# Selective scan, dynamic convolution, DFT, sedenion and MLP layers on images

A Trainium2 kernel in raw Bass, and a series of changes to it. Each change is traced through the code, then its result is given.

Each stage is a dict of per-engine generators that yield due values between groups of instructions; `merged` interleaves generators by lowest due value, and `together` builds one program per engine from the stages it is given. The first layer runs over `NT` = 6 pieces of `TT` = 384 tokens: `prepare` projects and convolves a piece into `mem.u`, `mem.delta` and `mem.du`, `scan` runs the state recurrence and sums into three PSUM banks, and `finish` applies LayerNorm, the gate and the output projection. Due values fix only the order of instructions on one engine. Between engines, and between dependent instructions on one engine other than matmuls that follow each other on the tensor engine, order comes from semaphores taken from two pools of 78 used in turn. `in_sequence` separates stages with a drain on every engine and a shared count.

## The inputs

The reference program's inputs, by name, type and shape:

~~~text
x: float32 [8, 192, 48, 48]
L0_conv_in_proj_w: float32 [768, 192]
L0_conv_conv_w: float32 [384, 1, 3, 3]
L0_conv_conv_b: float32 [384]
L0_conv_x_proj_w: float32 [44, 384]
L0_conv_dt_proj_w: float32 [384, 12]
L0_conv_dt_proj_b: float32 [384]
L0_conv_A_log: float32 [384, 16]
L0_conv_D_param: float32 [384]
L0_conv_ln_g: float32 [384]
L0_conv_ln_b: float32 [384]
L0_conv_out_proj_w: float32 [192, 384]
L0_conv_fuse_w: float32 [192, 192, 1, 1]
L0_conv_fuse_b: float32 [192]
L1_conv_w1: float32 [48, 192]
L1_conv_gamma: float32 [48]
L1_conv_beta: float32 [48]
L1_conv_running_mean: float32 [48]
L1_conv_running_var: float32 [48]
L1_conv_w2: float32 [1728, 48]
L1_conv_b2: float32 [1728]
L1_conv_bias: float32 [192]
L2_conv_fc1_w: float32 [16, 2]
L2_conv_fc1_b: float32 [16]
L2_conv_fc2_w: float32 [2, 16]
L2_conv_fc2_b: float32 [2]
L2_conv_mlp1_w: float32 [768, 192]
L2_conv_mlp1_b: float32 [768]
L2_conv_mlp2_w: float32 [192, 768]
L2_conv_mlp2_b: float32 [192]
L2_conv_n1_g: float32 [192]
L2_conv_n1_b: float32 [192]
L2_conv_n2_g: float32 [192]
L2_conv_n2_b: float32 [192]
L3_conv_norm1_g: float32 [192]
L3_conv_norm1_b: float32 [192]
L3_conv_w_sed: float32 [16, 192, 192]
L3_conv_proj_w: float32 [192, 192]
L3_conv_proj_b: float32 [192]
L3_conv_norm2_g: float32 [192]
L3_conv_norm2_b: float32 [192]
L3_conv_fc1_w: float32 [192, 768]
L3_conv_fc1_b: float32 [768]
L3_conv_fc2_w: float32 [768, 192]
L3_conv_fc2_b: float32 [192]
~~~

## The kernel

This version passes the check below. Parts that the changes do not touch are left out, as marked.

~~~python
from contextlib import ExitStack
import numpy as np
import concourse.bass as bass
from concourse import mybir
F32 = mybir.dt.float32
ALU = mybir.AluOpType
ACT = mybir.ActivationFunctionType
AXX = mybir.AxisListType.X
H = W = 48
L = H * W
C = 192
CH = 96
DI = 384
ND = DI // 128
NS = 16
R = 12
FF = 768
NF = FF // 128
Q = 384
TR = 8
TT = TR * W
NT = H // TR
WH = 24
KH = 25
GRP = 6
HID = 16
PAIR = 23 * C // 12
WIN = 4
NW = (H // WIN) * (W // WIN)
EPS = 1e-5
def merged(programs):
    heads = []
    for n, p in enumerate(programs):
        due = next(p, None)
        if due is not None:
            heads.append((due, n, p))
    while heads:
        due, n, p = min(heads, key=lambda h: h[:2])
        heads.remove((due, n, p))
        yield due
        due_next = next(p, None)
        if due_next is not None:
            heads.append((max(due, due_next), n, p))
# ... lines 44 to 47 left out
    def __init__(self, sem):
        self.sem, self.n = sem, 0
# ... lines 50 to 85 left out
class Core:
    POOL = 78
    def __init__(self, nc, ctx, d):
        self.nc, self.ctx, self.d = nc, ctx, d
        self.pools = [[ctx.enter_context(nc.semaphore(f"pool{p}_{n}")) for n in range(self.POOL)] for p in range(2)]
        self.parity = 0
        self.used = 0
    def sb(self, name, shape):
        return self.ctx.enter_context(self.nc.sbuf_tensor(name, shape, F32))
    def sems(self, n):
        self.used += n
        return self.pools[self.parity][self.used - n:self.used]
    def in_sequence(self, shares, *stages):
# ... lines 99 to 101 left out
        def program(name):
            def steps(eng):
                for n, st in enumerate(stages):
                    if name in st:
                        for due in st[name](eng):
                            yield starts[n] + (starts[n + 1] - starts[n]) * due
                    if n + 1 < len(stages):
                        yield starts[n + 1]
                        eng.drain().then_inc(through, 1)
                        eng.wait_ge(through, len(names) * (n + 1))
            return steps
        return {name: program(name) for name in names}
    def together(self, *stages):
        other = [s.num for s in self.pools[1 - self.parity]]
        with self.nc.Block() as block:
            @block.sync
            def _(sp):
                sp.sem_clear(range(other[0], other[-1] + 1))
                in_turn([st["sync"](sp) for st in stages if "sync" in st])
            @block.tensor
            def _(pe):
                in_turn([st["tensor"](pe) for st in stages if "tensor" in st])
            @block.vector
            def _(dve):
                in_turn([st["vector"](dve) for st in stages if "vector" in st])
            @block.scalar
            def _(act):
                in_turn([st["scalar"](act) for st in stages if "scalar" in st])
            @block.gpsimd
            def _(pool):
                in_turn([st["gpsimd"](pool) for st in stages if "gpsimd" in st])
        self.parity ^= 1
        self.used = 0
    def even(self):
        if self.parity:
            self.together()
LOADS = dict(w_in=[96, 2, 768], conv_w=[128, ND * 9], vec384=[128, 5, ND], a_log=[128, ND * NS],
# ... lines 139 to 142 left out
CONV_B, D_PAR, LN_G, LN_B, DT_B = range(5)
N1G, N1B, M2B, PROJ_B, F2B = range(5)
N2G, N2B, L3N1G, L3N1B, L3N2G, L3N2B = range(6)
FIRST = ("w_in", "conv_w", "vec384", "a_log", "w_xp", "w_dt", "ident")
def setup_layer_0(k):
    nc, d = k.nc, k.d
    loaded, built, a_exp, a_done = k.sems(4)
    def sync(sp):
# ... lines 151 to 154 left out
        sp.wait_ge(loaded, 16 * len(FIRST))
    def gpsimd(pool):
        yield 0
        nc.gpsimd.memset(k.ones[:], 1.0 / DI).then_inc(built, 1)
        nc.gpsimd.memset(k.eps[:], EPS).then_inc(built, 1)
    def scalar(act):
        yield .9
        act.wait_ge(loaded, 16 * len(FIRST))
        nc.scalar.activation(k.A[:], k.t["a_log"][:], ACT.Exp).then_inc(a_exp, 1)
    def vector(dve):
        yield .95
        dve.wait_ge(a_exp, 1)
        nc.vector.tensor_scalar(k.A[:], k.A[:], -1.0, None, ALU.mult).then_inc(a_done, 1)
    return dict(sync=sync, gpsimd=gpsimd, scalar=scalar, vector=vector)
def setup_weights(k):
    nc, d = k.nc, k.d
    loaded, tmp_s, mm, rooted, b_mm = k.sems(5)
    late = ("out_w", "fuse_w", "fc1w", "col", "back")
    ar = k.arena
    out_w = ar[0:96, 0:768].rearrange("p (a n) -> p a n", a=2)
# ... lines 175 to 188 left out
    def scalar(act):
        yield .5
        act.wait_ge(loaded, 16 * n_load)
        nc.scalar.activation(k.bn_r[:], k.t["bn"][:, 3:4], ACT.Sqrt, bias=k.eps[0:48, :]).then_inc(rooted, 1)
    def vector(dve):
        own = Tally(tmp_s)
# ... lines 195 to 226 left out
    def tensor(pe):
        yield .5
        pe.wait_ge(loaded, 16 * n_load)
        for m in range(ND):
            for kc in range(2):
                last = nc.tensor.matmul(k.P[:, m, 0:C], out_w[:, kc, m * 128:m * 128 + 128], fuse_w[:, kc, :],
                                        start=kc == 0, stop=kc == 1)
            last.then_inc(mm, 1)
        for w, b, at in (("m1", N2B, 0), ("f1", L3N2B, 8)):
            for m in range(NF):
                for kc in range(2):
                    last = nc.tensor.matmul(k.P[:, 4, at + m:at + m + 1], k.t[w][:, kc, m * 128:m * 128 + 128],
                                            k.t["lnv"][:, b, kc:kc + 1], start=kc == 0, stop=kc == 1)
        last.then_inc(b_mm, 1)
    return dict(sync=sync, scalar=scalar, vector=vector, tensor=tensor)
def setup_sedenion(k):
# ... lines 243 to 259 left out
    def vector(dve):
# ... lines 261 to 272 left out
        yield .35
        nc.vector.tensor_scalar(ws2, ws, -2.0, None, ALU.mult).then_inc(w_ready, 1)
        path = (ws, ws2, ws, ws2, ws)
        for n in range(4):
# ... lines 277 to 284 left out
        yield .92
        nc.vector.tensor_scalar(ws, ws, 1.0 / 16, None, ALU.mult).then_inc(w_ready, 1)
    def tensor(pe):
        for mo in range(2):
            for j in range(16):
                yield .25
                if mo == 0 and j == 0:
                    pe.wait_ge(loaded, 16)
                for kc in range(2):
                    last = nc.tensor.matmul(k.P[0:96, 3, mo * 16 + j:mo * 16 + j + 1], ws[:, kc, j, mo * 96:mo * 96 + 96],
                                            k.t["lnv"][:, L3N1B, kc:kc + 1], start=kc == 0, stop=kc == 1)
        last.then_inc(b_mm, 1)
    return dict(sync=sync, vector=vector, tensor=tensor)
class PieceMemory:
    def __init__(self, loads_ahead, **parts):
        self.loads_ahead = loads_ahead
        self.x, self.u, self.delta, self.du, self.bc, self.banks = (parts[n] for n in ("x", "u", "delta", "du", "bc", "banks"))
        self.y, self.rstd, self.sz, self.tot, self.fo = (parts[n] for n in ("y", "rstd", "sz", "tot", "fo"))
        self.next = None
def prepare(k, b, j, mem):
    nc, v = k.nc, k.t["vec384"]
    (loaded, kept_rows, border, in_mm, copied, conv, u_done, xp_mm, xp_done, dt_mm, soft, bc_out,
     delta) = k.sems(13)
    at = 1 if j == 0 else 2
    row0 = 0 if j == 0 else TR * j + 1
    rows = min(TR * j + TR + 1, H) - row0
    n_tok = rows * W
    off = (row0 - TR * j) * W
    bank = mem.banks
    dt_bank = [bank[(m + 1) % 3] for m in range(ND)]
    def sync(sp):
        if mem.loads_ahead == 0 or j == 0:
            yield 0
            load_piece(k, sp, b, j, mem, loaded)
        yield .6
        sp.wait_ge(xp_done, 1)
        sp.dma_start(mem.bc, k.xp[R:R + 2 * NS, :]).then_inc(bc_out, 16)
        yield 1
        sp.wait_ge(bc_out, 16)
    def gpsimd(pool):
        yield 0
        if j == 0:
            nc.gpsimd.memset(k.xin[:, :, 0, 1:W + 1], 0.0).then_inc(border, 1)
            nc.gpsimd.memset(k.xin[:, :, :, 0], 0.0).then_inc(border, 1)
            nc.gpsimd.memset(k.xin[:, :, :, W + 1], 0.0).then_inc(border, 1)
            nc.gpsimd.memset(k.state[:], 0.0).then_inc(border, 1)
        else:
            nc.gpsimd.tensor_copy(k.xin[:, :, 0:2, :], k.xin[:, :, TR:TR + 2, :]).then_inc(kept_rows, 1)
            if j == NT - 1:
                pool.wait_ge(kept_rows, 1)
                nc.gpsimd.memset(k.xin[:, :, TR + 1, :], 0.0).then_inc(border, 1)
    def tensor(pe):
        yield .02
        if mem.loads_ahead == 0 or j == 0:
            pe.wait_ge(loaded, 16)
        for m in range(ND):
            for kc in range(2):
                last = nc.tensor.matmul(bank[m][:, 0:n_tok], k.t["w_in"][:, kc, m * 128:m * 128 + 128],
                                        mem.x[:, kc, off:off + n_tok], start=kc == 0, stop=kc == 1)
            last.then_inc(in_mm, 1)
        yield .6
        for m in range(ND):
            pe.wait_ge(copied, m + 1)
            pe.wait_ge(u_done, m + 1)
            last = nc.tensor.matmul(bank[0][0:R + 2 * NS, 0:TT], k.t["w_xp"][:, m, :], mem.u[:, m, :],
                                    start=m == 0, stop=m == ND - 1)
        last.then_inc(xp_mm, 1)
        yield .65
        pe.wait_ge(xp_done, 1)
        for m in range(ND):
            nc.tensor.matmul(dt_bank[m][:, 0:TT], k.t["w_dt"][:, m * 128:m * 128 + 128], k.xp[0:R, :],
                             start=True, stop=True).then_inc(dt_mm, 1)
    def scalar(act):
        for m in range(ND):
            yield .05 + .02 * m
            act.wait_ge(in_mm, m + 1)
            if m == 0 and j > 0:
                act.wait_ge(kept_rows, 1)
            if m == 0 and j == 0:
                act.wait_ge(border, 3)
            nc.scalar.activation(k.xin[:, m, at:at + rows, 1:W + 1],
                                 bank[m][:, 0:n_tok].rearrange("p (r c) -> p r c", c=W), ACT.Copy).then_inc(copied, 1)
        for m in range(ND):
            yield .55 + .01 * m
            act.wait_ge(conv, 8 * ND + m + 1)
            nc.scalar.activation(mem.u[:, m, :], mem.u[:, m, :], ACT.Silu).then_inc(u_done, 1)
        yield .62
        act.wait_ge(xp_mm, 1)
        nc.scalar.activation(k.xp[:], bank[0][0:R + 2 * NS, 0:TT], ACT.Copy).then_inc(xp_done, 1)
        for m in range(ND):
            yield .68 + .02 * m
            act.wait_ge(dt_mm, m + 1)
            nc.scalar.activation(mem.delta[:, m, :], dt_bank[m][:, 0:TT], ACT.Abs, bias=v[:, DT_B, m:m + 1]).then_inc(soft, 1)
        yield .75
        act.wait_ge(soft, ND)
        nc.scalar.activation(mem.delta, mem.delta, ACT.Exp, scale=-1.0).then_inc(soft, 1)
        act.wait_ge(soft, ND + 1)
        nc.scalar.activation(mem.delta, mem.delta, ACT.Ln, bias=1.0).then_inc(soft, 1)
    def vector(dve):
        for tap in range(9):
            dy, dx = divmod(tap, 3)
            for m in range(ND):
                yield .12 + .4 * tap / 9 + .01 * m
                src = k.xin[:, m, dy:dy + TR, dx:dx + W]
                acc = mem.u[:, m, :].rearrange("p (r c) -> p r c", c=W)
                wt = k.t["conv_w"][:, m * 9 + tap:m * 9 + tap + 1]
                if tap == 0:
                    dve.wait_ge(copied, m + 1)
                    if m == 0 and j in (0, NT - 1):
                        dve.wait_ge(border, 4 if j == 0 else 1)
                    nc.vector.tensor_scalar(acc, src, wt, v[:, CONV_B, m:m + 1], ALU.mult, ALU.add).then_inc(conv, 1)
                else:
                    dve.wait_ge(conv, (tap - 1) * ND + m + 1)
                    nc.vector.scalar_tensor_tensor(acc, src, wt, acc, ALU.mult, ALU.add).then_inc(conv, 1)
        for m in range(ND):
            yield .7 + .02 * m
            dve.wait_ge(soft, m + 1)
            nc.vector.tensor_scalar(mem.du[:, m, :], dt_bank[m][:, 0:TT], v[:, DT_B, m:m + 1], None, ALU.add).then_inc(delta, 1)
        yield .9
        dve.wait_ge(delta, ND)
        dve.wait_ge(soft, ND + 2)
        nc.vector.scalar_tensor_tensor(mem.delta, mem.du, 0.0, mem.delta, ALU.max, ALU.add).then_inc(delta, 1)
        dve.wait_ge(delta, ND + 1)
        dve.wait_ge(u_done, ND)
        nc.vector.tensor_tensor(mem.du, mem.delta, mem.u, ALU.mult).then_inc(delta, 1)
    return dict(sync=sync, gpsimd=gpsimd, tensor=tensor, scalar=scalar, vector=vector)
def load_piece(k, sp, b, j, mem, loaded):
# ... lines 412 to 414 left out
def scan(k, b, j, mem):
    nc = k.nc
    loaded, bc_even, bc_odd, decay, inp, scanned, kept, times_c, added, summed = k.sems(10)
    N = NS // 2 * ND
    DG = 2
    END = N + 2.0
    bc_in = (bc_even, bc_odd)
    def sync(sp):
        for p in range(NS // 2):
# ... lines 424 to 426 left out
            src = mem.bc.rearrange("(a s) n -> a s n", a=2)[:, 2 * p:2 * p + 2, :].unsqueeze(0)
            sp.dma_start(k.bc[:, p % 2, :, :, :], src.to_broadcast([128, 2, 2, TT])).then_inc(bc_in[p % 2], 16)
            if p == 2 and mem.loads_ahead and j + 1 < NT:
                load_piece(k, sp, b, j + 1, mem.next, loaded)
# ... lines 431 to 433 left out
    def scalar(act):
        for g in range(0, N, DG):
# ... lines 436 to 438 left out
            for n in range(g, g + DG):
                p, m = divmod(n, ND)
                for sub in range(2):
                    at = m * NS + 2 * p + sub
                    nc.scalar.activation(k.a[:, n % (2 * ND), sub, :], mem.delta[:, m, :], ACT.Exp,
                                         scale=k.A[:, at:at + 1]).then_inc(decay, 1)
    def vector(dve):
        def pair_sum(n):
            dve.wait_ge(times_c, n + 1)
            nc.vector.tensor_tensor(k.hw[:, n % 3, 0, :], k.hw[:, n % 3, 0, :], k.hw[:, n % 3, 1, :], ALU.add).then_inc(added, 1)
        for n in range(N):
            yield n / END
# ... lines 451 to 455 left out
            nc.vector.tensor_tensor(k.hw[:, n % 3, :, :], mem.du[:, m, :].unsqueeze(1).to_broadcast([128, 2, TT]),
                                    k.bc[:, p % 2, 0, :, :], ALU.mult).then_inc(inp, 1)
            dve.wait_ge(inp, n + 1)
            for sub in range(2):
                dve.wait_ge(decay, 2 * n + sub + 1)
                at = m * NS + 2 * p + sub
                nc.vector.tensor_tensor_scan(k.hw[:, n % 3, sub, :], k.a[:, n % (2 * ND), sub, :], k.hw[:, n % 3, sub, :],
                                             k.state[:, at:at + 1], ALU.mult, ALU.add).then_inc(scanned, 1)
            if n >= 1:
                yield (n + .2) / END
                pair_sum(n - 1)
        yield (N + .2) / END
        pair_sum(N - 1)
    def gpsimd(pool):
        for n in range(N):
            yield (n + .1) / END
            p, m = divmod(n, ND)
            if m == 0:
                pool.wait_ge(bc_in[p % 2], 16 * (p // 2 + 1))
            pool.wait_ge(scanned, 2 * n + 2)
            nc.gpsimd.tensor_copy(k.state[:, m * NS + 2 * p:m * NS + 2 * p + 2], k.hw[:, n % 3, :, TT - 1]).then_inc(kept, 1)
            pool.wait_ge(kept, n + 1)
            nc.gpsimd.tensor_tensor(k.hw[:, n % 3, :, :], k.hw[:, n % 3, :, :], k.bc[:, p % 2, 1, :, :],
                                    ALU.mult).then_inc(times_c, 1)
    def tensor(pe):
        for n in range(N):
            yield (n + 1.5) / END
            p, m = divmod(n, ND)
            pe.wait_ge(added, n + 1)
            nc.tensor.matmul(mem.banks[m][:, 0:TT], k.t["ident"][:], k.hw[:, n % 3, 0, :],
                             start=p == 0, stop=p == NS // 2 - 1).then_inc(summed, 1)
    return dict(sync=sync, gpsimd=gpsimd, tensor=tensor, scalar=scalar, vector=vector)
def finish(k, j, mem):
# ... lines 489 to 494 left out
    def vector(dve):
        for m in range(ND):
            yield .01 * m
            nc.vector.scalar_tensor_tensor(y3[:, m, :], mem.u[:, m, :], v[:, D_PAR, m:m + 1], mem.banks[m][:, 0:TT],
                                           ALU.mult, ALU.add).then_inc(y_done, 1)
        yield .05
        dve.wait_ge(y_done, ND)
        nc.vector.tensor_tensor(tot, y3[:, 0, :], y3[:, 1, :], ALU.add).then_inc(ysum, 1)
        dve.wait_ge(ysum, 1)
        nc.vector.tensor_tensor(tot, tot, y3[:, 2, :], ALU.add).then_inc(ysum, 1)
        for m in range(ND):
            yield .2 + .02 * m
            dve.wait_ge(mean_mm, 1)
            nc.vector.tensor_tensor(y3[:, m, :], y3[:, m, :], mem.banks[0][:, 0:TT], ALU.subtract).then_inc(cent, 1)
        yield .4
        dve.wait_ge(sq, ND)
        nc.vector.tensor_tensor(tot, mem.delta[:, 0, :], mem.delta[:, 1, :], ALU.add).then_inc(sqsum, 1)
        dve.wait_ge(sqsum, 1)
        nc.vector.tensor_tensor(tot, tot, mem.delta[:, 2, :], ALU.add).then_inc(sqsum, 1)
        yield .6
        dve.wait_ge(root, 1)
        nc.vector.reciprocal(mem.rstd, mem.rstd).then_inc(rstd, 1)
        for m in range(ND):
            yield .65 + .02 * m
            if m == 0:
                dve.wait_ge(rstd, 1)
                dve.wait_ge(cent, ND)
                dve.wait_ge(z_done, ND)
            nc.vector.tensor_tensor(y3[:, m, :], y3[:, m, :], mem.rstd, ALU.mult).then_inc(norm, 1)
        for m in range(ND):
            yield .74 + .03 * m
            dve.wait_ge(affine, m + 1)
            nc.vector.tensor_tensor(y3[:, m, :], y3[:, m, :], mem.sz[:, m, :], ALU.mult).then_inc(gate, 1)
    def tensor(pe):
        for m in range(ND):
            yield .02 + .01 * m
            pe.wait_ge(y_done, m + 1)
            for kc in range(2):
                last = nc.tensor.matmul(mem.banks[m][:, 0:TT], k.t["w_in"][:, kc, DI + m * 128:DI + m * 128 + 128],
                                        mem.x[:, kc, 0:TT], start=kc == 0, stop=kc == 1)
            last.then_inc(z_mm, 1)
        yield .15
        pe.wait_ge(z_done, 1)
        pe.wait_ge(ysum, 2)
        nc.tensor.matmul(mem.banks[0][:, 0:TT], k.ones[:], tot, start=True, stop=True).then_inc(mean_mm, 1)
        yield .45
        pe.wait_ge(sqsum, 2)
        pe.wait_ge(z_done, 2)
        nc.tensor.matmul(mem.banks[1][:, 0:TT], k.ones[:], tot, start=True, stop=True).then_inc(var_mm, 1)
        yield .82
        pe.wait_ge(gate, ND)
        pe.wait_ge(cent, ND)
        for mo in range(2):
            for m in range(ND):
                last = nc.tensor.matmul(mem.banks[(2, 0)[mo]][0:96, 0:TT], k.w_of[:, m, mo * 96:mo * 96 + 96], y3[:, m, :],
                                        start=m == 0, stop=m == ND - 1)
            last.then_inc(out_mm, 1)
    def scalar(act):
        for m in range(ND):
            yield .06 + .02 * m
            act.wait_ge(z_mm, m + 1)
            nc.scalar.activation(mem.sz[:, m, :], mem.banks[m][:, 0:TT], ACT.Silu).then_inc(z_done, 1)
        for m in range(ND):
            yield .25 + .03 * m
            act.wait_ge(cent, m + 1)
            nc.scalar.activation(mem.delta[:, m, :], y3[:, m, :], ACT.Square).then_inc(sq, 1)
        yield .5
        act.wait_ge(var_mm, 1)
        nc.scalar.activation(mem.rstd, mem.banks[1][:, 0:TT], ACT.Sqrt, bias=k.eps[:]).then_inc(root, 1)
        for m in range(ND):
            yield .66 + .03 * m
            act.wait_ge(norm, m + 1)
            nc.scalar.activation(y3[:, m, :], y3[:, m, :], ACT.Identity, bias=v[:, LN_B, m:m + 1],
                                 scale=v[:, LN_G, m:m + 1]).then_inc(affine, 1)
        for mo in range(2):
            yield .85 + .05 * mo
            act.wait_ge(out_mm, mo + 1)
            nc.scalar.activation(fo[:, mo, :], mem.banks[(2, 0)[mo]][0:96, 0:TT], ACT.Identity,
                                 bias=k.t["vec192"][:, 0, mo:mo + 1]).then_inc(out, 1)
    def sync(sp):
        yield .95
# ... lines 576 to 580 left out
def instance_norm_and_conv(k, b):
# ... lines 582 to 589 left out
    def vector(dve):
# ... lines 591 to 602 left out
        dve.wait_ge(own, c.n)
        nc.vector.tensor_copy(k.rs[:, 0:2], k.mv[:, 0:2, 1]).then_inc(st, 1)
        yield .2
        dve.wait_ge(root, 1)
        link(nc.vector.reciprocal(k.rs[:, 0:2], k.rs[:, 0:2]))
        nc.vector.scalar_tensor_tensor(shift, k.mv[:, 0:2, 0], -1.0, k.rs[:, 0:2], ALU.mult, ALU.mult).then_inc(rstd, 1)
        for mo in range(2):
            yield .3 + .05 * mo
            dve.wait_ge(normed, mo + 1)
            nc.vector.tensor_tensor(k.x1p[:, mo, 1:H + 1, 1:W + 1], fused[:, mo, :].rearrange("p (r c) -> p r c", c=W),
                                    k.xres[:, mo, :].rearrange("p (r c) -> p r c", c=W), ALU.add).then_inc(x1, 1)
        yield .5
        dve.wait_ge(t_mm, 1)
# ... lines 616 to 619 left out
        dve.wait_ge(w_mm, 1)
        nc.vector.tensor_tensor(k.wts[:], k.P[0:96, 1, 0:8], t["b2"][:].rearrange("p a n -> p (a n)"), ALU.add).then_inc(taps, 1)
        for tap, (dy, dx) in ((1, (0, 1)), (2, (0, 2)), (3, (1, 0))):
            for mo in range(2):
# ... lines 624 to 627 left out
                if tap == 1:
                    dve.wait_ge(first_tap, mo + 1)
                    dve.wait_ge(border, 3)
                else:
                    dve.wait_ge(conv, 2 * (tap - 2) + mo + 1)
                if tap < 3:
                    nc.vector.scalar_tensor_tensor(dst, src, wt, dst, ALU.mult, ALU.add).then_inc(conv, 1)
                    continue
                for a in range(2):
                    cols = slice(a * WH, a * WH + WH)
                    nc.vector.scalar_tensor_tensor(
                        k.x2t[:, mo, :, a * H:a * H + H].rearrange("p w h -> p h w"),
                        src[:, :, cols], wt, dst[:, :, cols], ALU.mult, ALU.add).then_inc(conv, 1)
    def scalar(act):
        yield .2
        act.wait_ge(st, 1)
        nc.scalar.activation(k.rs[:, 0:2], k.rs[:, 0:2], ACT.Sqrt, bias=k.eps[0:96, :]).then_inc(root, 1)
        for mo in range(2):
            yield .25 + .05 * mo
            act.wait_ge(rstd, 1)
            nc.scalar.activation(fused[:, mo, :], fused[:, mo, :], ACT.Identity, bias=shift[:, mo:mo + 1],
                                 scale=k.rs[:, mo:mo + 1]).then_inc(normed, 1)
        for mo in range(2):
            yield .4
# ... lines 652 to 668 left out
    def tensor(pe):
        yield .45
        pe.wait_ge(pooled, 2)
        for kc in range(2):
            last = nc.tensor.matmul(k.P[0:48, 0, 0:1], t["w1"][:, kc, :], k.pool[:, kc:kc + 1], start=kc == 0, stop=kc == 1)
        last.then_inc(t_mm, 1)
        yield .5
        pe.wait_ge(tvec, 1)
        for mo in range(2):
            for tap in range(4):
                last = nc.tensor.matmul(k.P[0:96, 1, mo * 4 + tap:mo * 4 + tap + 1], t["w2"][:, tap, mo * 96:mo * 96 + 96],
                                        k.tv[:], start=True, stop=True)
        last.then_inc(w_mm, 1)
# ... lines 682 to 685 left out
    def tensor(pe):
        for n in range(WH // 2):
            yield n / 12
            if n >= 5:
                pe.wait_ge(copied, n - 4)
            for w in range(2):
                for kc in range(2):
                    last = nc.tensor.transpose(k.P[0:96, n % 5, w * C + kc * 96:w * C + kc * 96 + 96],
                                               k.x2t[:, kc, 2 * n + w, :], k.t["ident"][0:96, 0:96])
            last.then_inc(tr, 1)
# ... lines 696 to 711 left out
def layer_norm(k, src, dst, g=None, b=None, transposed=None, add_bias=None, store=None):
# ... lines 713 to 767 left out
    def tensor(pe):
        for n in range(half):
            yield .26 + .05 * n
            pe.wait_ge(norm, 2 * n + 2)
            if n >= 5:
                pe.wait_ge(copied, n - 4)
            for kc in range(2):
                for w in range(2):
                    at = kc * C + w * 96
                    last = nc.tensor.transpose(k.P[0:96, n % 5, at:at + 96], dst[:, 2 * n + w, kc * 96:kc * 96 + 96],
                                               k.t["ident"][0:96, 0:96])
            last.then_inc(tr, 1)
# ... lines 780 to 787 left out
def channel_mlp(k, begin, end, src, res, out, w1, b1, w2, store=None):
    nc, t = k.nc, k.t
    up, act_done, down, added, stored, stat = k.sems(6)
    NCH = end - begin
    END = NCH + .5
    def tensor(pe):
        def first(j):
            for m in range(NF):
                yield max(0, j - 1 + m / 12) / END
                n = j * NF + m
                if n >= 3:
                    pe.wait_ge(act_done, n - 2)
                for kc in range(2):
                    last = nc.tensor.matmul(k.P[:, n % 3, 0:Q], t[w1][:, kc, m * 128:m * 128 + 128],
                                            src[:, kc, 4 * (begin + j):4 * (begin + j) + 4, :].rearrange("p w n -> p (w n)"),
                                            start=kc == 0, stop=kc == 1)
                last.then_inc(up, 1)
        def second(j):
            for w in range(4):
                yield (j + .5 + w / 8) / END
                pe.wait_ge(act_done, NF * (j + 1))
                n = 4 * j + w
                if n >= 2:
                    pe.wait_ge(added, n - 1)
                for m in range(NF):
                    last = nc.tensor.matmul(k.P[0:96, 3 + n % 2, 0:C], k.hid[:, j % 2, m, w * 96:w * 96 + 96],
                                            t[w2][:, m, :], start=m == 0, stop=m == NF - 1)
                last.then_inc(down, 1)
        yield from first(0)
        for j in range(NCH):
            if j + 1 < NCH:
                yield from first(j + 1)
            yield from second(j)
    def scalar(act):
        for j in range(NCH):
            for m in range(NF):
# ... lines 824 to 828 left out
                nc.scalar.activation(k.hid[:, j % 2, m, :], k.P[:, n % 3, 0:Q], ACT.Gelu,
                                     bias=t[b1][:, m:m + 1]).then_inc(act_done, 1)
    def vector(dve):
        for n in range(4 * NCH):
            yield (n // 4 + .5 + (n % 4 + 1) / 8) / END
            w = 4 * begin + n
            dve.wait_ge(down, n + 1)
            nc.vector.tensor_tensor(out[:, w, :], k.P[0:96, 3 + n % 2, 0:C], res[:, w, :], ALU.add).then_inc(added, 1)
            if store is None and n >= 1:
                dve.wait_ge(added, n)
# ... lines 839 to 853 left out
def rows_dft(k):
    nc = k.nc
    norm = layer_norm(k, k.xT, k.xn, N1G, N1B)
    mm, copied, out, back, zero = k.sems(5)
    scr = k.d["spec_in"]
    NORM = .6
    def beside_norm(name, eng, *steps):
        return merged([(NORM * due for due in norm[name](eng))] + [st(eng) for st in steps])
    def tensor(pe):
        for n in range(12):
            yield .3 + n / 30
            if n % 3 == 0:
                pe.wait_ge(norm["shifted"], n // 3 + 1)
            if n >= 5:
                pe.wait_ge(copied, n - 4)
            nc.tensor.matmul(k.P[0:96, n % 5, 0:Q], k.t["row_f"][:],
                             k.xn[:, 2 * n:2 * n + 2, :].rearrange("p w c -> p (w c)"), start=True, stop=True).then_inc(mm, 1)
    def scalar(act):
        for n in range(12):
            yield .3 + n / 30
            act.wait_ge(mm, n + 1)
            nc.scalar.activation(k.spec[:, n * Q:n * Q + Q], k.P[0:96, n % 5, 0:Q], ACT.Copy).then_inc(copied, 1)
    def vector(dve):
        yield .68
        dve.wait_ge(mm, 12)
        nc.vector.memset(k.Rb[:, 23 * C:25 * C], 0.0).then_inc(zero, 1)
    def sync(sp):
        for j in range(3):
            yield .3 + (4 * j + 4) / 30
            sp.wait_ge(copied, 4 * j + 4)
            for a in range(2):
                sp.dma_start(scr[:, a * WH + 8 * j:a * WH + 8 * j + 8, :],
# ... lines 886 to 891 left out
        sp.dma_start(Rk[0:48, 0:23, :], scr[1:24].rearrange("k w c -> w k c")).then_inc(back, 16)
        sp.dma_start(Rk[48:96, 0:23, :], scr[25:48].rearrange("k w c -> w k c")).then_inc(back, 16)
        sp.dma_start(Rk[0:48, 23, :], scr[0]).then_inc(back, 16)
        sp.dma_start(Rk[0:48, 24, :], scr[24]).then_inc(back, 16)
        yield 1
        sp.wait_ge(back, 64)
    return dict(sync=sync, tensor=tensor, gpsimd=lambda pool: beside_norm("gpsimd", pool), scalar=lambda act: beside_norm("scalar", act, scalar),
                vector=lambda dve: beside_norm("vector", dve, vector))
CHUNKS = [(PAIR * j, PAIR, 2) for j in range(12)] + [(23 * C, 2 * C, 1)]
def frequencies(k, first, end):
    nc = k.nc
    hid_mm, gel, acc_mm, got = k.sems(4)
    chunks = CHUNKS[first:end]
    steps = [(j, s, g) for j, (_, _, ns) in enumerate(chunks) for s in range(ns) for g in range(GRP)]
    ends = {j: n for n, (j, _, _) in enumerate(steps)}
    END = len(steps) + 1.0
    NB = 4
    def tensor(pe):
        def hidden(n):
            j, s, g = steps[n]
            c0, cols, _ = chunks[j]
            if n >= 3:
                pe.wait_ge(gel, n - 2)
            nc.tensor.matmul(k.P[:, n % 3, 0:cols], k.G[:, s, g * 128:g * 128 + 128], k.Rb[:, c0:c0 + cols],
                             start=True, stop=True).then_inc(hid_mm, 1)
        yield 0
        hidden(0)
        hidden(1)
        for n, (j, s, g) in enumerate(steps):
            yield n / END
            if n + 2 < len(steps):
                hidden(n + 2)
            cols, ns = chunks[j][1:]
            pe.wait_ge(gel, n + 1)
            if j >= 2 and s == 0 and g == 0:
                pe.wait_ge(got, j - 1)
            nc.tensor.matmul(k.P[0:96, 3 + j % 2, 0:cols], k.V[:, s, g, :], k.fh[:, n % NB, 0:cols],
                             start=(s == 0 and g == 0), stop=(s == ns - 1 and g == GRP - 1)).then_inc(acc_mm, 1)
    def scalar(act):
        for n, (j, s, g) in enumerate(steps):
# ... lines 932 to 936 left out
            nc.scalar.activation(k.fh[:, n % NB, 0:cols], k.P[:, n % 3, 0:cols], ACT.Gelu,
                                 bias=k.t["fc1b"][:, 0:1]).then_inc(gel, 1)
    def vector(dve):
        for j, (c0, cols, _) in enumerate(chunks):
            yield (ends[j] + .5) / END
            dve.wait_ge(acc_mm, ends[j] + 1)
            nc.vector.tensor_copy(k.spec[:, c0:c0 + cols], k.P[0:96, 3 + j % 2, 0:cols]).then_inc(got, 1)
    return dict(tensor=tensor, scalar=scalar, vector=vector)
def rows_inverse(k):
# ... lines 946 to 960 left out
    def tensor(pe):
        for n in range(12):
            yield .5 + n / 24
            if n == 0:
                pe.wait_ge(back, 32)
            if n >= 5:
                pe.wait_ge(added, n - 4)
            nc.tensor.matmul(k.P[0:96, n % 5, 0:Q], k.t["row_i"][:], k.back[:, n * Q:n * Q + Q],
                             start=True, stop=True).then_inc(mm, 1)
    def vector(dve):
        for n in range(12):
            yield .5 + n / 24
            dve.wait_ge(mm, n + 1)
            part = k.xT[:, 2 * n:2 * n + 2, :].rearrange("p w c -> p (w c)")
            nc.vector.tensor_tensor(part, k.P[0:96, n % 5, 0:Q], part, ALU.add).then_inc(added, 1)
            if n == 0:
                dve.wait_ge(added, 1)
                nc.vector.tensor_scalar(k.xT[0:1, 0, :], k.xT[0:1, 0, :], k.t["fc2b"][:, 0:1], None, ALU.add).then_inc(fixed, 1)
                dve.wait_ge(fixed, 1)
            else:
# ... lines 981 to 1001 left out
BITS = [row_bit(0), row_bit(1), column_bit(0), column_bit(1)]
DVE_PARTS = ((slice(None), 0), (slice(None), 1, slice(16, WH)))
POOL_PARTS = ((slice(None), 1, slice(0, 16)),)
# ... lines 1005 to 1015 left out
    def vector(dve):
        yield from transform(dve, nc.vector, path, DVE_PARTS, dve_done, 0, .8)
    def gpsimd(pool):
        yield from transform(pool, nc.gpsimd, path, POOL_PARTS, pool_done, 0, 1)
# ... lines 1020 to 1028 left out
def transformed_products(k):
# ... lines 1030 to 1032 left out
    def tensor(pe):
        for n in range(32):
            yield n / 64
            p, mo = divmod(n, 2)
            if n >= 5:
                pe.wait_ge(copied, n - 4)
            for kc in range(2):
                last = nc.tensor.matmul(k.P[0:96, n % 5, 0:NW].rearrange("p (b a r) -> p b a r", b=6, a=2),
                                        k.wsed[:, kc, p, mo * 96:mo * 96 + 96], positions(k.yg, kc, p),
                                        start=kc == 0, stop=kc == 1)
            last.then_inc(mm, 1)
# ... lines 1044 to 1050 left out
    def vector(dve):
        yield .5
        dve.wait_ge(copied, 32)
        dve.wait_ge(mm, 32)
        yield from transform(dve, nc.vector, path, DVE_PARTS, dve_back, .5, .4)
    def gpsimd(pool):
        yield .5
        pool.wait_ge(copied, 32)
        pool.wait_ge(mm, 32)
        yield from transform(pool, nc.gpsimd, path, POOL_PARTS, pool_back, .5, .5)
    def sync(sp):
# ... lines 1062 to 1068 left out
def corrections(k, first, end):
# ... lines 1070 to 1073 left out
    END = sum(weight) + 2.0
    due = [sum(weight[:n]) / END for n in range(end - first + 1)]
    def tensor(pe):
        for n in range(end - first):
            kk, mo = divmod(first + n, 2)
            terms = [(kc, i) for kc in range(2) for i in minus[kk]]
            for m, (kc, i) in enumerate(terms):
                if m % 4 == 0:
                    yield due[n] + (due[n + 1] - due[n]) * m / len(terms)
                if m == 0 and n >= 5:
                    pe.wait_ge(added, n - 4)
                last = nc.tensor.matmul(k.P[0:96, n % 5, 0:NW].rearrange("p (b a r) -> p b a r", b=6, a=2),
                                        k.wsed[:, kc, i ^ kk, mo * 96:mo * 96 + 96], positions(k.cm, kc, i),
                                        start=m == 0, stop=m == len(terms) - 1)
            last.then_inc(mm, 1)
    def vector(dve):
        for n in range(end - first):
# ... lines 1091 to 1094 left out
            nc.vector.tensor_tensor(at, k.P[0:96, n % 5, 0:NW].rearrange("p (b a r) -> p b a r", b=6, a=2), at,
                                    ALU.add).then_inc(added, 1)
    return dict(tensor=tensor, vector=vector)
def project(k):
# ... lines 1099 to 1103 left out
    def scalar(act):
        for n in range(32):
            yield n / 128
            kk, mo = divmod(n, 2)
            nc.scalar.activation(positions(k.yg, mo, kk), positions(k.wa, mo, kk), ACT.Gelu,
                                 bias=k.sed_b[:, mo * 16 + kk:mo * 16 + kk + 1]).then_inc(gel, 1)
    def tensor(pe):
        for n in range(WH):
            yield .25 + .7 * n / WH
            if n == 0:
                pe.wait_ge(gel, 32)
            if n >= 5:
                pe.wait_ge(added, n - 4)
            for kc in range(2):
                last = nc.tensor.matmul(k.P[0:96, n % 5, 0:C], k.yg[:, kc, n, :], k.t["proj"][:, kc, :],
                                        start=kc == 0, stop=kc == 1)
            last.then_inc(pr_mm, 1)
    def vector(dve):
        for n in range(WH):
# ... lines 1123 to 1125 left out
            dve.wait_ge(pr_mm, n + 1)
            nc.vector.tensor_tensor(k.xT[:, n, :], k.P[0:96, n % 5, 0:C], k.res[:, n, :], ALU.add).then_inc(added, 1)
            if n >= 1:
                dve.wait_ge(added, n)
# ... lines 1130 to 1133 left out
def setup_and_layer_0(k, b):
    k.together(k.in_sequence((0, 35, 35, 0), setup_layer_0(k), prepare(k, b, 0, k.alone[0])), setup_weights(k))
    for j in range(NT):
        beside = ([finish(k, j - 1, k.alone[j - 1])] if j else []) + ([prepare(k, b, j + 1, k.alone[j + 1])] if j + 1 < NT else [])
        k.together(scan(k, b, j, k.alone[j]), k.in_sequence((0,) + (1,) * len(beside) + (0,), *beside),
                   *([] if j else [setup_sedenion(k)]))
    k.together(finish(k, NT - 1, k.alone[NT - 1]))
UNITS = ([("norm_conv", 36), ("token_major", 25), ("rows", 34)] + [("freq", 16)] * 13
         + [("rows_inv", 26), ("norm_2", 18)] + [("mlp", 17)] * 6
         + [("norm_3", 12), ("transform", 11), ("products", 40)] + [("correct", 9)] * 16
         + [("project", 30), ("norm_4", 13)] + [("mlp_out", 17)] * 6)
CUTS = (0, 6, 14, 21, 28, 44)
SHARES = (((0, 36, 25, 6, 28, 32, 0), (0, 36, 78, 29, 0)),
          ((0, 128, 0), (0, 36, 78, 29, 0)),
# ... lines 1148 to 1180 left out
def layers_kernel(nc, d, nb):
    with ExitStack() as ctx:
# ... lines 1183 to 1185 left out
        k.eps = k.sb("eps", [128, 1])
        k.A = k.sb("A", [128, ND * NS])
        k.sed_b = k.sb("sedenion_bias", [96, 32])
        k.bn_r = k.sb("bn_rstd", [48, 1])
        k.G = k.sb("dft_fc1", [96, 2, GRP * 128])
        k.V = k.sb("fc2_idft", [128, 2, GRP, 96])
        k.w_of = k.sb("w_out_fuse", [128, ND, C])
        k.state = k.sb("state", [128, ND * NS])
        k.st = k.sb("bn_parts", [96, WH * 6])
        k.mv = k.sb("mean_var", [96, WH, 2])
        k.rs = k.sb("rstd_tok", [96, WH])
        k.pool = k.sb("pooled", [96, 2])
        k.tv = k.sb("t_vec", [48, 1])
# ... lines 1199 to 1209 left out
        k.arena = ctx.enter_context(nc.sbuf_tensor("arena", [128, ARENA], F32))
        def part(parts, at, *shape):
            n = int(np.prod(shape))
            assert at + n <= ARENA
# ... lines 1214 to 1218 left out
        M = 2 * L
# ... lines 1220 to 1230 left out
        WS = 2 * 16 * C
# ... lines 1232 to 1237 left out
        k.P = ctx.enter_context(nc.psum_tensor("psum", [128, 8, 512], F32))
        bc_dram = [d["bc"][n] for n in range(2)]
        banks = [[k.P[:, n + m, :] for m in range(ND)] for n in (5, 0)]
        ends = dict(y=a_all[:, 0:3 * TT], rstd=a_all[:, 3 * TT:4 * TT], tot=a_all[:, 7 * TT:8 * TT],
                    sz=a_all[:, 4 * TT:7 * TT].rearrange("p (a n) -> p a n", a=ND),
                    fo=bc_all[0:96, 0:2 * TT].rearrange("p (a n) -> p a n", a=2))
        k.beside = [PieceMemory(1, x=xpc[:, j % 2, :, :], u=u, delta=delta, du=du, bc=bc_dram[0], banks=banks[0], **ends)
                    for j in range(NT)]
        for j in range(NT - 1):
            k.beside[j].next = k.beside[j + 1]
        second = [part(128, n * ND * TT, ND, TT) for n in range(3)]
        at = 3 * ND * TT
        ends = dict(y=part(128, at, 3 * TT), rstd=part(128, at + 3 * TT, TT), tot=part(128, at + 4 * TT, TT),
                    sz=part(128, at + 5 * TT, ND, TT), fo=part(96, at + 8 * TT, 2, TT))
        x_alone = [xpc[:, 0, :, :], xpc[:, 1, :, :], part(96, at + 10 * TT, 2, TT + W)]
        k.alone = []
        for j in range(NT):
            set_u, set_delta, set_du = second if j % 2 else (u, delta, du)
            k.alone.append(PieceMemory(0, x=x_alone[j % 3], u=set_u, delta=set_delta, du=set_du, bc=bc_dram[j % 2],
                                       banks=banks[j % 2], **ends))
        setup_and_layer_0(k, 0)
        k.even()
        if nb > 1:
            with nc.Fori(0, nb - 1) as b:
                later_layers(k, b, b + 1)
                k.even()
        later_layers(k, nb - 1, None)
ARENA = 6144 + 3 * 4608
def laid_out(i):
# ... lines 1267 to 1281 left out
    out = dict(
# ... lines 1283 to 1292 left out
        fc1b=np.tile(i["L2_conv_fc1_b"], 8).reshape(128, 1), fc2v=np.tile(i["L2_conv_fc2_w"].T, (8, 1)),
        fc2b=i["L2_conv_fc2_b"][:1].reshape(1, 1),
        m1=halves(i["L2_conv_mlp1_w"].T), m1b=i["L2_conv_mlp1_b"].reshape(NF, 128).T, m2=chunks(i["L2_conv_mlp2_w"].T),
        rows=np.tile(np.stack(rows)[None], (96, 1, 1)), lnv=np.stack(lnv, 1), signs=np.tile(signs[None], (96, 1, 1)),
# ... lines 1297 to 1299 left out
        fc1w=np.tile(i["L2_conv_fc1_w"].T[None], (96, 1, 1)),
# ... lines 1301 to 1303 left out
def kernel(**inputs):
# ... lines 1305 to 1309 left out
    d = {n: nc.dram_tensor("in_" + n, a.shape, F32, kind="ExternalInput").ap() for n, a in arrays.items()}
    d["out"] = nc.dram_tensor("out", (nb, 96, WH, C), F32, kind="ExternalOutput").ap()
    d["bc"] = nc.dram_tensor("bc_scratch", (2, 2 * NS, TT), F32, kind="Internal").ap()
    for name in ("w_minus", "w_hat"):
        d[name] = nc.dram_tensor(name + "_scratch", (96, 2, 16, C), F32, kind="Internal").ap()
    d["fused"] = nc.dram_tensor("fused_scratch", (96, 2, L), F32, kind="Internal").ap()
    d["resid"] = nc.dram_tensor("residual_scratch", (96, WH, C), F32, kind="Internal").ap()
    d["spec_in"] = nc.dram_tensor("spec_in_scratch", (48, 48, C), F32, kind="Internal").ap()
    d["spec_out"] = nc.dram_tensor("spec_out_scratch", (48, 48, C), F32, kind="Internal").ap()
# ... lines 1319 to 1323 left out
~~~

## The check

Each version is built for the chip and then run in the instruction-level simulator with its race detector on. The run must end, and the outputs must be finite and agree with the reference within bounds. A version can fail by a data race (a PSUM bank conflict among them), a semaphore race, a deadlock, NaN or inf, wrong values, a read of memory that it has not written, or a refusal by the build. The simulator fills memory that was never written with NaN and refuses most reads of bytes that still belong to an earlier tile.

## Change 1, to the kernel above

~~~diff
--- before.py
+++ after.py
@@ -515,15 +515,16 @@
         dve.wait_ge(root, 1)
         nc.vector.reciprocal(mem.rstd, mem.rstd).then_inc(rstd, 1)
         for m in range(ND):
-            yield .65 + .02 * m
+            yield .65 + .03 * m
             if m == 0:
                 dve.wait_ge(rstd, 1)
                 dve.wait_ge(cent, ND)
                 dve.wait_ge(z_done, ND)
             nc.vector.tensor_tensor(y3[:, m, :], y3[:, m, :], mem.rstd, ALU.mult).then_inc(norm, 1)
-        for m in range(ND):
-            yield .74 + .03 * m
-            dve.wait_ge(affine, m + 1)
+            dve.wait_ge(norm, 2 * m + 1)
+            nc.vector.tensor_scalar(y3[:, m, :], y3[:, m, :], v[:, LN_G, m:m + 1], v[:, LN_B, m:m + 1],
+                                    ALU.mult, ALU.add).then_inc(norm, 1)
+            dve.wait_ge(norm, 2 * m + 2)
             nc.vector.tensor_tensor(y3[:, m, :], y3[:, m, :], mem.sz[:, m, :], ALU.mult).then_inc(gate, 1)
     def tensor(pe):
         for m in range(ND):
@@ -541,7 +542,7 @@
         pe.wait_ge(sqsum, 2)
         pe.wait_ge(z_done, 2)
         nc.tensor.matmul(mem.banks[1][:, 0:TT], k.ones[:], tot, start=True, stop=True).then_inc(var_mm, 1)
-        yield .82
+        yield .75
         pe.wait_ge(gate, ND)
         pe.wait_ge(cent, ND)
         for mo in range(2):
@@ -561,11 +562,6 @@
         yield .5
         act.wait_ge(var_mm, 1)
         nc.scalar.activation(mem.rstd, mem.banks[1][:, 0:TT], ACT.Sqrt, bias=k.eps[:]).then_inc(root, 1)
-        for m in range(ND):
-            yield .66 + .03 * m
-            act.wait_ge(norm, m + 1)
-            nc.scalar.activation(y3[:, m, :], y3[:, m, :], ACT.Identity, bias=v[:, LN_B, m:m + 1],
-                                 scale=v[:, LN_G, m:m + 1]).then_inc(affine, 1)
         for mo in range(2):
             yield .85 + .05 * mo
             act.wait_ge(out_mm, mo + 1)
~~~

In `finish`, the LayerNorm scale and shift of `y3` moves from `scalar` to `vector`, between the `mem.rstd` and `mem.sz` multiplies, and the output matmuls fall due at .75. Two things are to be checked: whether each `norm` count waited for covers the `y3[:, m, :]` write just before it, and whether the new due values leave every engine's merged order free of circular waits.

In block `m` the `mem.rstd` multiply and the new `tensor_scalar` each add one to `norm`. A block starts with the count at `2 * m`, because the preceding block waited for that value. So the waits 1 and 2, 3 and 4, 5 and 6 are each reached only by the write just issued. The Trainium skill, "VectorE: DVE Perf Modes", says that program order alone does not make such a same-engine read safe and that a semaphore does, and each one has it. `mem.sz` is covered by `dve.wait_ge(z_done, ND)`, and `gate` reaches 3 only after the last write of `y3`.

The vector steps fall due at .65, .68 and .71. They wait on `rstd` and `cent` from their own engine, at .6 and up to .24, and on `z_done` from scalar steps up to .10. The matmuls at .75 wait on `gate` from .71, and `scalar` at .85 and .90 waits on `out_mm` from .75.

`merged` emits lower due values first, so every engine's program runs in rising due order, and each of these cross-engine waits looks to a step with a lower due value than its own. No circle closes through them.

Verdict: it passes the check.

Result: the version passed the check.

## Change 2, to the kernel above

This one passes the check and is taken as given; a later change starts from it.

~~~diff
--- before.py
+++ after.py
@@ -303,8 +303,9 @@
         self.next = None
 def prepare(k, b, j, mem):
     nc, v = k.nc, k.t["vec384"]
-    (loaded, kept_rows, border, in_mm, copied, conv, u_done, xp_mm, xp_done, dt_mm, soft, bc_out,
-     delta) = k.sems(13)
+    (loaded, kept_rows, border, in_mm, copied, conv, conv_pool, u_done, xp_mm, xp_done, dt_mm, soft, bc_out,
+     delta) = k.sems(14)
+    n_dve = ND - 1
     at = 1 if j == 0 else 2
     row0 = 0 if j == 0 else TR * j + 1
     rows = min(TR * j + TR + 1, H) - row0
~~~

## Change 3, on top of change 2

~~~diff
--- before.py
+++ after.py
@@ -165,6 +165,9 @@
         yield .95
         dve.wait_ge(a_exp, 1)
         nc.vector.tensor_scalar(k.A[:], k.A[:], -1.0, None, ALU.mult).then_inc(a_done, 1)
+        for tap in range(9):
+            nc.vector.tensor_scalar(k.conv_diag[:, tap, :], k.t["ident"][:], k.t["conv_w"][:, (ND - 1) * 9 + tap:(ND - 1) * 9 + tap + 1],
+                                    None, ALU.mult).then_inc(a_done, 1)
     return dict(sync=sync, gpsimd=gpsimd, scalar=scalar, vector=vector)
 def setup_weights(k):
     nc, d = k.nc, k.d
@@ -296,16 +299,16 @@
         last.then_inc(b_mm, 1)
     return dict(sync=sync, vector=vector, tensor=tensor)
 class PieceMemory:
-    def __init__(self, loads_ahead, **parts):
-        self.loads_ahead = loads_ahead
+    def __init__(self, loads_ahead, conv_shared, **parts):
+        self.loads_ahead, self.conv_shared = loads_ahead, conv_shared
         self.x, self.u, self.delta, self.du, self.bc, self.banks = (parts[n] for n in ("x", "u", "delta", "du", "bc", "banks"))
         self.y, self.rstd, self.sz, self.tot, self.fo = (parts[n] for n in ("y", "rstd", "sz", "tot", "fo"))
         self.next = None
 def prepare(k, b, j, mem):
     nc, v = k.nc, k.t["vec384"]
-    (loaded, kept_rows, border, in_mm, copied, conv, conv_pool, u_done, xp_mm, xp_done, dt_mm, soft, bc_out,
+    (loaded, kept_rows, border, in_mm, copied, conv, conv_pe, u_done, xp_mm, xp_done, dt_mm, soft, bc_out,
      delta) = k.sems(14)
-    n_dve = ND - 1
+    n_dve = ND - 1 if mem.conv_shared else ND
     at = 1 if j == 0 else 2
     row0 = 0 if j == 0 else TR * j + 1
     rows = min(TR * j + TR + 1, H) - row0
@@ -343,10 +346,21 @@
                 last = nc.tensor.matmul(bank[m][:, 0:n_tok], k.t["w_in"][:, kc, m * 128:m * 128 + 128],
                                         mem.x[:, kc, off:off + n_tok], start=kc == 0, stop=kc == 1)
             last.then_inc(in_mm, 1)
+        for tap in range(9 if mem.conv_shared else 0):
+            yield .12 + .3 * tap / 9
+            if tap == 0:
+                pe.wait_ge(copied, ND)
+                if j in (0, NT - 1):
+                    pe.wait_ge(border, 4 if j == 0 else 1)
+            dy, dx = divmod(tap, 3)
+            last = nc.tensor.matmul(bank[ND - 1][:, 0:TT].rearrange("p (r c) -> p r c", c=W), k.conv_diag[:, tap, :],
+                                    k.xin[:, ND - 1, dy:dy + TR, dx:dx + W], start=tap == 0, stop=tap == 8)
+            if tap == 8:
+                last.then_inc(conv_pe, 1)
         yield .6
         for m in range(ND):
             pe.wait_ge(copied, m + 1)
-            pe.wait_ge(u_done, m + 1)
+            pe.wait_ge(u_done, min(ND, m + 1 + ND - n_dve))
             last = nc.tensor.matmul(bank[0][0:R + 2 * NS, 0:TT], k.t["w_xp"][:, m, :], mem.u[:, m, :],
                                     start=m == 0, stop=m == ND - 1)
         last.then_inc(xp_mm, 1)
@@ -365,9 +379,14 @@
                 act.wait_ge(border, 3)
             nc.scalar.activation(k.xin[:, m, at:at + rows, 1:W + 1],
                                  bank[m][:, 0:n_tok].rearrange("p (r c) -> p r c", c=W), ACT.Copy).then_inc(copied, 1)
-        for m in range(ND):
+        if mem.conv_shared:
+            yield .5
+            act.wait_ge(conv_pe, 1)
+            nc.scalar.activation(mem.u[:, ND - 1, :], bank[ND - 1][:, 0:TT], ACT.Silu,
+                                 bias=v[:, CONV_B, ND - 1:ND]).then_inc(u_done, 1)
+        for m in range(n_dve):
             yield .55 + .01 * m
-            act.wait_ge(conv, 8 * ND + m + 1)
+            act.wait_ge(conv, 8 * n_dve + m + 1)
             nc.scalar.activation(mem.u[:, m, :], mem.u[:, m, :], ACT.Silu).then_inc(u_done, 1)
         yield .62
         act.wait_ge(xp_mm, 1)
@@ -384,7 +403,7 @@
     def vector(dve):
         for tap in range(9):
             dy, dx = divmod(tap, 3)
-            for m in range(ND):
+            for m in range(n_dve):
                 yield .12 + .4 * tap / 9 + .01 * m
                 src = k.xin[:, m, dy:dy + TR, dx:dx + W]
                 acc = mem.u[:, m, :].rearrange("p (r c) -> p r c", c=W)
@@ -395,7 +414,7 @@
                         dve.wait_ge(border, 4 if j == 0 else 1)
                     nc.vector.tensor_scalar(acc, src, wt, v[:, CONV_B, m:m + 1], ALU.mult, ALU.add).then_inc(conv, 1)
                 else:
-                    dve.wait_ge(conv, (tap - 1) * ND + m + 1)
+                    dve.wait_ge(conv, (tap - 1) * n_dve + m + 1)
                     nc.vector.scalar_tensor_tensor(acc, src, wt, acc, ALU.mult, ALU.add).then_inc(conv, 1)
         for m in range(ND):
             yield .7 + .02 * m
@@ -1139,6 +1158,7 @@
         k.together(scan(k, b, j, k.alone[j]), k.in_sequence((0,) + (1,) * len(beside) + (0,), *beside),
                    *([] if j else [setup_sedenion(k)]))
     k.together(finish(k, NT - 1, k.alone[NT - 1]))
+CONV_SHARED = (1, 0, 1, 1, 0, 0)
 UNITS = ([("norm_conv", 36), ("token_major", 25), ("rows", 34)] + [("freq", 16)] * 13
          + [("rows_inv", 26), ("norm_2", 18)] + [("mlp", 17)] * 6
          + [("norm_3", 12), ("transform", 11), ("products", 40)] + [("correct", 9)] * 16
@@ -1190,6 +1210,7 @@
         k.bn_r = k.sb("bn_rstd", [48, 1])
         k.G = k.sb("dft_fc1", [96, 2, GRP * 128])
         k.V = k.sb("fc2_idft", [128, 2, GRP, 96])
+        k.conv_diag = k.sb("conv_diagonals", [128, 9, 128])
         k.w_of = k.sb("w_out_fuse", [128, ND, C])
         k.state = k.sb("state", [128, ND * NS])
         k.st = k.sb("bn_parts", [96, WH * 6])
@@ -1242,7 +1263,7 @@
         ends = dict(y=a_all[:, 0:3 * TT], rstd=a_all[:, 3 * TT:4 * TT], tot=a_all[:, 7 * TT:8 * TT],
                     sz=a_all[:, 4 * TT:7 * TT].rearrange("p (a n) -> p a n", a=ND),
                     fo=bc_all[0:96, 0:2 * TT].rearrange("p (a n) -> p a n", a=2))
-        k.beside = [PieceMemory(1, x=xpc[:, j % 2, :, :], u=u, delta=delta, du=du, bc=bc_dram[0], banks=banks[0], **ends)
+        k.beside = [PieceMemory(1, CONV_SHARED[j], x=xpc[:, j % 2, :, :], u=u, delta=delta, du=du, bc=bc_dram[0], banks=banks[0], **ends)
                     for j in range(NT)]
         for j in range(NT - 1):
             k.beside[j].next = k.beside[j + 1]
@@ -1254,7 +1275,7 @@
         k.alone = []
         for j in range(NT):
             set_u, set_delta, set_du = second if j % 2 else (u, delta, du)
-            k.alone.append(PieceMemory(0, x=x_alone[j % 3], u=set_u, delta=set_delta, du=set_du, bc=bc_dram[j % 2],
+            k.alone.append(PieceMemory(0, 1, x=x_alone[j % 3], u=set_u, delta=set_delta, du=set_du, bc=bc_dram[j % 2],
                                        banks=banks[j % 2], **ends))
         setup_and_layer_0(k, 0)
         k.even()
~~~

When `conv_shared` is set, the last channel block's convolution in `prepare` becomes nine matmuls with `conv_diag` into `bank[ND - 1]`, and `scalar` applies bias and Silu from there. Two things are to be checked: whether each `u_done` count waited for covers the `mem.u` block then read, and whether `bank[ND - 1]` passes between copy, convolution, Silu and `dt_bank` use with every access ordered.

With `conv_shared` set, `n_dve` is 2 and `scalar` first writes block 2, then blocks 0 and 1, so `u_done` reads 1, 2, 3 in that order. `tensor` waits for `min(ND, m + 1 + ND - n_dve)`, which is 2, 3, 3 for blocks 0, 1, 2. Each value includes the block read. With it clear, the waits are 1, 2, 3 over blocks 0, 1, 2.

`bank[2]` is written by the input projection and read by the copy that brings `copied` to 3. Tap 0 waits for `copied` at `ND` and, at the border pieces, for `border`. The ninth matmul alone increments `conv_pe`; the Trainium skill, "TensorE: Matmul & The Clock Gate", says that matmuls complete in program order, so it stands for all nine taps. Silu waits for it and reads the bank. `dt_bank[1]` is the same bank, and its matmul follows the `u_done` waits on `tensor`.

The weights `conv_diag` are written before the drain that ends `setup_layer_0`. The due values rise along the chain: .09, .12 to .39, .5, .6, .65.

Verdict: it passes the check.

Result: the version passed the check.

## Change 4, on top of change 1

~~~diff
--- before.py
+++ after.py
@@ -542,7 +542,7 @@
         pe.wait_ge(sqsum, 2)
         pe.wait_ge(z_done, 2)
         nc.tensor.matmul(mem.banks[1][:, 0:TT], k.ones[:], tot, start=True, stop=True).then_inc(var_mm, 1)
-        yield .75
+        yield .82
         pe.wait_ge(gate, ND)
         pe.wait_ge(cent, ND)
         for mo in range(2):
@@ -562,6 +562,11 @@
         yield .5
         act.wait_ge(var_mm, 1)
         nc.scalar.activation(mem.rstd, mem.banks[1][:, 0:TT], ACT.Sqrt, bias=k.eps[:]).then_inc(root, 1)
+        for m in range(ND):
+            yield .66 + .03 * m
+            act.wait_ge(norm, m + 1)
+            nc.scalar.activation(y3[:, m, :], y3[:, m, :], ACT.Identity, bias=v[:, LN_B, m:m + 1],
+                                 scale=v[:, LN_G, m:m + 1]).then_inc(affine, 1)
         for mo in range(2):
             yield .85 + .05 * mo
             act.wait_ge(out_mm, mo + 1)
~~~

In `finish`, `scalar` gains an Identity activation per block of `y3` with `LN_G` and `LN_B`, which waits on `norm` and increments `affine`, and the output matmuls fall due at .82. Two things are to be checked: whether each `y3[:, m, :]` receives the scale and shift exactly once, and whether semaphores order every `scalar` access of `y3` against those of `vector` and `tensor`.

In the version it starts from, `vector` already runs a `tensor_scalar` on `y3[:, m, :]` that multiplies by `LN_G` and adds `LN_B`. The added Identity activation takes the same block, with `scale=v[:, LN_G, m:m + 1]` and `bias=v[:, LN_B, m:m + 1]`, and writes it in place. Both engines therefore scale and shift each block. That fault lies in the values and shows only when outputs are compared, after the accesses below.

`norm` rises twice per block: 1 is the `mem.rstd` multiply of block 0, and 2 is its `tensor_scalar`. At `m` = 0 `act.wait_ge(norm, m + 1)` asks for 1. The same count releases `dve.wait_ge(norm, 2 * m + 1)`, after which `vector` writes `y3[:, 0, :]`. One count lets both engines go, and the activation's read of `y3[:, 0, :]` has nothing that places it after that write; the due values .65 and .66 order nothing between engines.

The activation's own write is unordered too, because `affine` is waited on by neither `vector` nor `tensor`. Block 0 is a data race.

Verdict: it fails with a data race.

Result: the version failed with a data race.

~~~text
RaceCondition: Single-core race (core 0)
READ(arena) without proper synchronization with prior op WRITE(arena) which is DVE instruction #252, but this READ is only synchronized with DVE instructions through #251.
Prior Instruction I-1254 : DVE TensorScalarPtr wait:S[pool0_11]>=1 out=[dt.float32@arena_set+3456:[[19968, 128], [1, 384]]] in=[dt.float32@arena_set+3456:[[19968, 128], [1, 384]], dt.float32@vec384_set+6:[[15, 128], [1, 1]], dt.float32@vec384_set+9:[[15, 128], [1, 1]]] op0=AluOpType.mult reverse0=False op1=AluOpType.add reverse1=False apply_transpose=False is_tensor_scalar_addr=False is_scalar_tensor_tensor=False is_tensor_tensor_scan=False negate_second_output=False  update:S[pool0_11]++1
[cut]
~~~

## Change 5, on top of change 3

~~~diff
--- before.py
+++ after.py
@@ -535,15 +535,16 @@
         dve.wait_ge(root, 1)
         nc.vector.reciprocal(mem.rstd, mem.rstd).then_inc(rstd, 1)
         for m in range(ND):
-            yield .65 + .02 * m
+            yield .65 + .03 * m
             if m == 0:
                 dve.wait_ge(rstd, 1)
                 dve.wait_ge(cent, ND)
                 dve.wait_ge(z_done, ND)
             nc.vector.tensor_tensor(y3[:, m, :], y3[:, m, :], mem.rstd, ALU.mult).then_inc(norm, 1)
-        for m in range(ND):
-            yield .74 + .03 * m
-            dve.wait_ge(affine, m + 1)
+            dve.wait_ge(norm, 2 * m + 1)
+            nc.vector.tensor_scalar(y3[:, m, :], y3[:, m, :], v[:, LN_G, m:m + 1], v[:, LN_B, m:m + 1],
+                                    ALU.mult, ALU.add).then_inc(norm, 1)
+            dve.wait_ge(norm, 2 * m + 2)
             nc.vector.tensor_tensor(y3[:, m, :], y3[:, m, :], mem.sz[:, m, :], ALU.mult).then_inc(gate, 1)
     def tensor(pe):
         for m in range(ND):
@@ -561,7 +562,7 @@
         pe.wait_ge(sqsum, 2)
         pe.wait_ge(z_done, 2)
         nc.tensor.matmul(mem.banks[1][:, 0:TT], k.ones[:], tot, start=True, stop=True).then_inc(var_mm, 1)
-        yield .82
+        yield .75
         pe.wait_ge(gate, ND)
         pe.wait_ge(cent, ND)
         for mo in range(2):
~~~

In `finish`, `vector` now scales and shifts each `y3` block by `LN_G` and `LN_B` between its two multiplies, without waiting on `affine`, and the output matmuls fall due at .75. Two things are to be checked: whether the accesses of `y3` by `vector`, `scalar` and `tensor` are all ordered by semaphores, and whether the scale and shift reach each block exactly once.

The diff leaves the activation loop in `scalar` as it is: at .66 + .03 * m it waits `act.wait_ge(norm, m + 1)`, then reads and writes `y3[:, m, :]`. That count fitted one increment of `norm` per block. `vector` now makes two: for block 0, the `mem.rstd` multiply gives 1 and the new `tensor_scalar` gives 2.

When the count is 1, `act.wait_ge(norm, 1)` passes, and so does `dve.wait_ge(norm, 2 * m + 1)` at `m` = 0. The activation can then read `y3[:, 0, :]` while the `tensor_scalar` writes it, and no semaphore puts the read after the write. With `dve.wait_ge(affine, m + 1)` gone, the `mem.sz` multiply does not wait for the activation either. The output matmuls wait for `gate` and `cent`, neither of which covers the activation's write.

The scale and shift are now applied by both engines, so each block gets them twice. This second fault is one of values and would appear only in the final comparison; the unordered access to block 0 comes first, as a data race.

Verdict: it fails with a data race.

Result: the version failed with a data race.

~~~text
RaceCondition: Single-core race (core 0)
READ(arena) without proper synchronization with prior op WRITE(arena) which is DVE instruction #243, but this READ is only synchronized with DVE instructions through #242.
Prior Instruction I-1258 : DVE TensorScalarPtr wait:S[pool0_11]>=1 out=[dt.float32@arena_set+3456:[[19968, 128], [1, 384]]] in=[dt.float32@arena_set+3456:[[19968, 128], [1, 384]], dt.float32@vec384_set+6:[[15, 128], [1, 1]], dt.float32@vec384_set+9:[[15, 128], [1, 1]]] op0=AluOpType.mult reverse0=False op1=AluOpType.add reverse1=False apply_transpose=False is_tensor_scalar_addr=False is_scalar_tensor_tensor=False is_tensor_tensor_scan=False negate_second_output=False  update:S[pool0_11]++1
[cut]
~~~
